# Per-expert scale parameters moved from GpSimd to VectorE, row indices of the gathers and adds read straight from their tables, start-up order rearranged

A Trainium2 kernel in raw Bass, reviewed for correctness before it was run.

## The reference

~~~python
import numpy as np
import jax
import jax.numpy as jnp
def _softmax(x, axis=-1):
    return jax.nn.softmax(x, axis=axis)
def _gelu(x):
    return jax.nn.gelu(x, approximate=True)
def _silu(x):
    return jax.nn.silu(x)
def _sigmoid(x):
    return jax.nn.sigmoid(x)
def _layernorm(x, axis=-1, eps=1e-05):
    m = jnp.mean(x, axis=axis, keepdims=True)
    v = jnp.var(x, axis=axis, keepdims=True)
    return (x - m) / jnp.sqrt(v + eps)
def _scatter_add(tgt, idx, src, axis=0):
    return tgt.at[idx].add(src)
def _segment_sum(src, seg, n):
    return jax.ops.segment_sum(src, seg, n)
kernel_name = 'mk_cond_resid_d1_seqx_r4_8c6c49'
def setup_inputs(seed: int=0):
    np.random.seed(seed)
    _w = jnp.asarray
    def _rec_inputs():
        import jax
        import jax.numpy as jnp
        _rk = jax.random.key(seed)
        x = -0.0002928 + 1 * jax.random.normal(jax.random.fold_in(_rk, 1), (64, 64, 256), jnp.float32)
        _lenS = 64 - jax.random.randint(jax.random.fold_in(_rk, 7), (64,), 0, max(1, 64 // 4) + 1, jnp.int32)
        _lenS2 = 64 - jax.random.randint(jax.random.fold_in(_rk, 8), (64,), 0, max(1, 64 // 4) + 1, jnp.int32)
        cond_256 = -0.106481 + 1.03144 * jax.random.normal(jax.random.fold_in(_rk, 11), (64, 64), jnp.float32)
        return (x, cond_256)
    x, cond_256 = _rec_inputs()
    def _L0_cond_setup():
        import jax, jax.numpy as jnp
        import numpy as np
        TOP_K = 2
        EPS = 1e-06
        B, S, H, G, E, M = (2, 512, 256, 64, 8, 512)
        key = jax.random.key(seed)
        ks = jax.random.split(key, 16)
        s_h = 1.0 / np.sqrt(H)
        s_g = 1.0 / np.sqrt(G)
        s_m = 1.0 / np.sqrt(M)
        return {'x': jax.random.normal(ks[0], (B, S, H), jnp.float32), 'genre_embed': jax.random.normal(ks[1], (B, 1, G), jnp.float32), 'rms_w': jnp.ones((H,), jnp.float32), 'wg_W': jax.random.normal(ks[2], (H, E), jnp.float32) * s_h, 'wg_b': jnp.zeros((E,), jnp.float32), 'gg_W': jax.random.normal(ks[3], (G, E), jnp.float32) * s_g, 'gg_b': jnp.zeros((E,), jnp.float32), 'W1': jax.random.normal(ks[4], (E, H, M), jnp.float32) * s_h, 'b1': jnp.zeros((E, M), jnp.float32), 'W2': jax.random.normal(ks[5], (E, M, M), jnp.float32) * s_m, 'b2': jnp.zeros((E, M), jnp.float32), 'W3': jax.random.normal(ks[6], (E, M, H), jnp.float32) * s_m, 'b3': jnp.zeros((E, H), jnp.float32)}
    _L0_cond_all = _L0_cond_setup()
    _L0_cond_in = {k: v for k, v in _L0_cond_all.items() if k in ('rms_w', 'wg_W', 'wg_b', 'gg_W', 'gg_b', 'W1', 'b1', 'W2', 'b2', 'W3', 'b3')}
    del _L0_cond_all
    return {'x': x, 'cond_256': cond_256, 'L0_cond_rms_w': _L0_cond_in['rms_w'], 'L0_cond_wg_W': _L0_cond_in['wg_W'], 'L0_cond_wg_b': _L0_cond_in['wg_b'], 'L0_cond_gg_W': _L0_cond_in['gg_W'], 'L0_cond_gg_b': _L0_cond_in['gg_b'], 'L0_cond_W1': _L0_cond_in['W1'], 'L0_cond_b1': _L0_cond_in['b1'], 'L0_cond_W2': _L0_cond_in['W2'], 'L0_cond_b2': _L0_cond_in['b2'], 'L0_cond_W3': _L0_cond_in['W3'], 'L0_cond_b3': _L0_cond_in['b3']}
def reference(x, cond_256, L0_cond_rms_w, L0_cond_wg_W, L0_cond_wg_b, L0_cond_gg_W, L0_cond_gg_b, L0_cond_W1, L0_cond_b1, L0_cond_W2, L0_cond_b2, L0_cond_W3, L0_cond_b3):
    import jax
    import jax.numpy as jnp
    def _L0_cond_ref(x, genre_embed, rms_w, wg_W, wg_b, gg_W, gg_b, W1, b1, W2, b2, W3, b3):
        import jax, jax.numpy as jnp
        import numpy as np
        TOP_K = 2
        EPS = 1e-06
        E = W1.shape[0]
        var = jnp.mean(x * x, axis=-1, keepdims=True)
        xn = rms_w * (x * jax.lax.rsqrt(var + EPS))
        gate = xn @ wg_W + wg_b + (genre_embed @ gg_W + gg_b)
        gate_w = jax.nn.softmax(gate, axis=-1)
        topk_w, topk_i = jax.lax.top_k(gate_w, TOP_K)
        cw = jnp.sum(jax.nn.one_hot(topk_i, E, dtype=x.dtype) * topk_w[..., None], axis=-2)
        h1 = jax.nn.relu(jnp.einsum('bsh,ehm->bsem', x, W1) + b1)
        h2 = jax.nn.relu(jnp.einsum('bsem,emn->bsen', h1, W2) + b2)
        out_e = jnp.einsum('bsen,enh->bseh', h2, W3) + b3
        return jnp.einsum('bseh,bse->bsh', out_e, cw)
    x = x + _L0_cond_ref(x, cond_256[:, None, :], L0_cond_rms_w, L0_cond_wg_W, L0_cond_wg_b, L0_cond_gg_W, L0_cond_gg_b, L0_cond_W1, L0_cond_b1, L0_cond_W2, L0_cond_b2, L0_cond_W3, L0_cond_b3)
    return x
_drawn_inputs = setup_inputs
def setup_inputs(seed=0):
    import zlib
    import numpy as np
    out = dict(_drawn_inputs(seed))
    spreads = {'L0_cond_rms_w': (1.0, 0.2),
     'L0_cond_wg_b': (0.0, 0.1),
     'L0_cond_gg_b': (0.0, 0.1),
     'L0_cond_b1': (0.0, 0.32),
     'L0_cond_b2': (0.0, 0.1),
     'L0_cond_b3': (0.0, 0.1)}
    factors = {}
    for name, (base, spread) in spreads.items():
        noise = np.random.default_rng([zlib.crc32(name.encode()), seed]).standard_normal(out[name].shape)
        drawn = base * np.exp(spread * noise) if base else spread * noise
        out[name] = jnp.asarray(drawn.astype(out[name].dtype))
    for name, factor in factors.items():
        out[name] = (out[name] * factor).astype(out[name].dtype)
    return out
~~~

## The kernel before

This version passed the check below.

Parts that the change does not touch are left out, as marked.

~~~python
from contextlib import ExitStack
import concourse.bass as bass
from concourse import mybir
ALU = mybir.AluOpType
ACT = mybir.ActivationFunctionType
AX = mybir.AxisListType
RED = bass.bass_isa.ReduceOp
F32 = mybir.dt.float32
F16 = mybir.dt.float16
I32 = mybir.dt.int32
U32 = mybir.dt.uint32
P = 128
E = 8
H = 256
M = 512
N = 4096
J = N // P
G = 64
KH = H // P
KM = M // P
T = 256
SUB = T // P
MOST = (2 * N - E) // P + E
FULL = 2 * N // T
PAIRS = (MOST - 2 * FULL + 1) // 2
TILES = FULL + PAIRS
COLS = TILES * SUB
NAMES = FULL + 2 * PAIRS
ROW = H + E
RING = 3
BY_PE = 4
CHUNK = 2048
CHUNKS = 2 * E
WE = 2 * CHUNK
W1_AT, W3_AT, W2_AT = 0, KH * M, KH * M + KM * H
STAGES = 3
PRM = 12 + H
TOP_LOG = 15
EPS = 1e-6
FAR = 1 << 20
BATCH = 8
RUN = 4
RUNS = 2 * BATCH // RUN
HALF = CHUNK // 2
SUMS = 5
LEAST = (2 * N // P - E) // 2
FIRST = -(-LEAST // E)
PAIRED_AT = LEAST + 1
AFTER = PAIRED_AT + PAIRS - 1
LAST = TILES - 1
TILE_AT = [*range(LEAST), *range(FULL - 1, LAST), *range(LEAST, FULL - 1), LAST]
assert sorted(TILE_AT) == list(range(TILES))
OWN_EARLY = {PAIRED_AT - 5: (0, 0), PAIRED_AT - 4: (1, 0), PAIRED_AT - 3: (0, 1), PAIRED_AT - 2: (1, 1)}
FRONT = 2
PACE = 3
PLACES = 6
PLACE = [0 if q == CHUNKS - 1 else q % PLACES for q in range(CHUNKS)]
BEFORE = [max([p for p in range(q) if PLACE[p] == PLACE[q]], default=None) for q in range(CHUNKS)]
LOWS_AT, SQUARES_AT, SUMS_AT, HIGHS_AT, PARAMETERS_AT = {1: 2, 2: 3}, {}, {0: 1}, {0: 2, 1: 3}, {0: 1}
for rank in range(FRONT, E):
    begin = PACE * (rank - FRONT)
    SQUARES_AT.update({begin: 2 * rank, begin + 1: 2 * rank + 1})
    SUMS_AT[begin + 2] = rank
    HIGHS_AT.update({begin + 2: 2 * rank, begin + 3: 2 * rank + 1})
    LOWS_AT.update({begin + 3: 2 * rank, begin + 4: 2 * rank + 1})
    PARAMETERS_AT[begin + 3] = rank
    assert begin + 4 <= -(-LEAST * rank // E) - 2
assert max(LOWS_AT) < min(OWN_EARLY)
BATCHES = 2 * J // BATCH
SPAN = 2 * BATCH
LOWS_OF = {q: i for i, q in LOWS_AT.items()}
LOAD_AT = [None if BEFORE[q] is None or BEFORE[q] not in LOWS_OF else LOWS_OF[BEFORE[q]] + 1 for q in range(CHUNKS)]
ROWS_AT = {i: i + RING for i in range(BY_PE - RING, TILES - RING)}
GATHERS_AT = {0: (RING + 1,), 1: (RING + 2,), 2: (RING + 3, RING + 4), **{i: (i + RING + 2,) for i in range(3, TILES - RING - 2)}}
assert [n for at in GATHERS_AT.values() for n in at] == list(range(RING + 1, TILES))
EARLY = 8
OUT_PARTS = 8
OUT_EARLY = 3
WARM_START = 24
WARM_TILES = 16
WARM_LAYER = 24
BIAS, MANT = 127, 23
XT = 4
POWERS = (0, J // 4, J // 2, 3 * J // 4, 7 * J // 8, J)
FLOOR = 1.5 * 2.0 ** 23 * T
FLOOR_P = 1.5 * 2.0 ** 23 * P
QUAD = 4
Q4 = J // 4
def build_moe(nc, x, small_in, cond_in, weights, b3, out):
    x_ext = nc.dram_tensor("x_ext", (N + 1, ROW), F32, kind="Internal").ap()
    with ExitStack() as ctx:
        def sb(name, shape, dt):
            return ctx.enter_context(nc.sbuf_tensor(name, shape, dt))
        def sem(name):
            return ctx.enter_context(nc.semaphore(name))
        w_hi = sb("w_hi", [P, E * WE], F16)
        w_lo = sb("w_lo", [P, E * WE], F16)
        stage = sb("stage", [P, STAGES, CHUNK], F32)
        prm = sb("prm", [P, E, PRM], F32)
        area = sb("area", [P, J * H + RING * SUB * E], F32)
        ident = sb("ident", [P, P], F32)
        tab_from = sb("tab_from", [P, COLS], I32)
        tab_to = sb("tab_to", [P, COLS], I32)
        etile = sb("etile", [P, NAMES], I32)
        order = sb("order", [P, E], I32)
        cfrom = sb("cfrom", [P, RING, SUB], I32)
        cto = sb("cto", [P, RING, SUB], I32)
        cw = sb("cw", [P, RING, SUB], F32)
        cprm = sb("cprm", [P, RING, PRM], F32)
        behind = sb("behind", [P, P], F16)
        ones16 = sb("ones16", [P, P], F16)
        packed = sb("packed", [P, KH + KH * E + 2 * E * KM], F32)
        rmsw = packed[:, 0:KH]
        wg_in = packed[:, KH:KH + KH * E].rearrange("p (k e) -> p k e", k=KH)
        bias_in = packed[:, KH + KH * E:].rearrange("p (e c) -> p e c", e=E)
        at_front = [4 * WE]
# ... lines 117 to 199 left out
        peaks = w_lo[:, 5 * WE:5 * WE + 2 * P].bitcast(F32)
        def unread(first, n):
            return w_hi[:, first:first + n].bitcast(mybir.dt.bfloat16)
        def chunk_scale(q, a):
# ... lines 204 to 223 left out
            return TILE_AT[i] >= FULL
        def pair(i):
            return min(max(0, i - PAIRED_AT), PAIRS - 1)
        def halves_of(i):
            return MOST - SUB * i if i == LAST else SUB
        def two(i):
            return paired(i) and halves_of(i) == SUB
        def pieces_before(i):
            return i + pair(i) + max(0, i - (LAST - 2))
        def by_halves(i):
            return paired(i) or i >= LAST - 2
        def name_at(i, u):
            if paired(i):
                return PAIRED_AT + 2 * pair(i) + u
            return i if i < PAIRED_AT else i + PAIRS + 1
        def parameters_of(i, slot, u):
            return second_parameters(i) if paired(i) and u else cprm[:, slot, :]
        def xt(i):
            return xt_even if i % 2 == 0 else xt_odd
        def by_block(part, k):
            return part.rearrange("p (u k t) -> p k u t", u=SUB, k=KH)[:, k]
        def rows_of(i, a):
            return xr[:, a, :].rearrange("p (u h) -> p u h", u=SUB)[:, 0:halves_of(i)]
        def ej(ap):
            return ap.rearrange("p (j e) -> p e j", e=E)
        def je(ap):
            return ap.rearrange("p (j e) -> p j e", e=E)
        def rows(ap):
            return ap.rearrange("p (e j) -> p e j", e=E)
        def gathered(i):
            return sum(halves_of(n) for n in range(i % RING, i + 1, RING))
        def over_j(ap):
            return ap.unsqueeze(1).to_broadcast([P, J, E])
        def over_e(ap):
            return ap.unsqueeze(2).to_broadcast([P, J, E])
        bank = [ctx.enter_context(nc.psum_tensor(f"bank{b}", [P, 512], F32)) for b in range(5)]
        y_banks = ctx.enter_context(nc.psum_tensor("y_banks", [P, SUB, 512], F32))
        bank += [y_banks[:, u, :] for u in range(SUB)]
        bank.append(ctx.enter_context(nc.psum_tensor("bank7", [P, 512], F32)))
# ... lines 263 to 313 left out
        s_ext = sem("s_ext")
        s_sx = sem("s_sx")
        s_from = sem("s_from")
        s_tab = sem("s_tab")
        s_names = sem("s_names")
        s_pow = sem("s_pow")
        s_sums = sem("s_sums")
        s_rs = sem("s_rs")
        s_own = sem("s_own")
        s_idx = sem("s_idx")
        s_cfrom = sem("s_cfrom")
        s_own1 = sem("s_own1")
        s_own2 = sem("s_own2")
        s_prm = sem("s_prm")
        s_cw = sem("s_cw")
        s_xg = [sem(f"s_xg{s}") for s in range(RING)]
        s_xp = sem("s_xp")
        s_xp0 = sem("s_xp0")
        s_xhi0 = sem("s_xhi0")
        s_xs0 = sem("s_xs0")
# ... lines 334 to 354 left out
        def _(sp):
            for c in range(Q4):
                js = J // Q4
                if c == 1:
                    sp.dma_start(packed[:, :], small_in).then_inc(s_small, 16)
                sp.dma_start(area[:, c * js * H:(c + 1) * js * H],
                             x.rearrange("(p j) h -> p (j h)", p=P)[:, c * js * H:(c + 1) * js * H])\
                  .then_inc(s_x[c], 16)
            for n in range(OUT_PARTS):
                first, size = n * N // OUT_PARTS, N // OUT_PARTS
                at_row = first + (1 if first >= N // 2 else 0)
                sp.dma_start(x_ext[at_row:at_row + size, 0:H], x[first:first + size, :]).then_inc(s_ext, 16)
            sp.dma_start(x_ext[N // 2:N // 2 + 1, 0:H], x[0:1, :]).then_inc(s_ext, 16)
            sp.dma_start(x_ext[N // 2:N // 2 + 1, H:ROW], x[0:1, 0:E]).then_inc(s_ext, 16)
            def copy_out(first, end):
                for n in range(first, end):
                    rows = slice(n * N // OUT_PARTS, (n + 1) * N // OUT_PARTS)
                    sp.dma_start(out[rows, :], x[rows, :]).then_inc(s_out0, 16)
            copy_out(0, OUT_EARLY)
            sp.wait_ge(s_order, 1)
            labels = []
            def b3_rows(e):
                sp.dma_start(prm[:, e, 12:PRM], b3[bass.ds(labels[e], 1), :].to_broadcast([P, H]))\
                  .then_inc(s_b3[e], 16)
            def load(q):
                e = q // 2
# ... lines 381 to 409 left out
        def _(pool):
# ... lines 411 to 418 left out
            link(pool.memset(halves[:, :], -0.5))
            pool.memset(ones16[:, :], 1.0).then_inc(s_const, 1)
            link(pool.memset(ones32[:, :], 1.0))
            link(pool.memset(act_bias[:, 0:1], 1.5 * BIAS))
# ... lines 423 to 426 left out
            pool.iota(rank[:, :], pattern=[[-1, E]], base=E, channel_multiplier=0,
                      allow_small_or_imprecise_dtypes=True).then_inc(s_const, 1)
            def power_of_two(to, exponent, square):
                link(pool.tensor_scalar(exponent, square.bitcast(I32), -0.5 * 2.0 ** -MANT, 1.5 * BIAS,
                                        ALU.mult, ALU.add))
                return pool.tensor_scalar(to.bitcast(I32), exponent, float(TOP_LOG), 2.0 ** MANT, ALU.add, ALU.mult)
            def inverse(to, exponent):
                return pool.tensor_scalar(to.bitcast(I32), exponent, -2.0 ** MANT,
                                          (2.0 * BIAS - TOP_LOG) * 2.0 ** MANT, ALU.mult, ALU.add)
# ... lines 436 to 440 left out
            pool.iota(i_rank[:, :], pattern=[[1, E]], base=0, channel_multiplier=0,
                      allow_small_or_imprecise_dtypes=True).then_inc(s_const, 1)
            pool.iota(i_half[:, :], pattern=[[P, 2 * PAIRS + 1]], base=FULL * T - P, channel_multiplier=0,
                      allow_small_or_imprecise_dtypes=True).then_inc(s_const, 1)
            pool.iota(i_tile[:, 0:LEAST], pattern=[[T, LEAST]], base=0, channel_multiplier=0,
                      allow_small_or_imprecise_dtypes=True)
            pool.iota(i_tile[:, LEAST:PAIRED_AT], pattern=[[T, 1]], base=(FULL - 1) * T, channel_multiplier=0,
                      allow_small_or_imprecise_dtypes=True)
            pool.iota(i_tile[:, PAIRED_AT:PAIRED_AT + 2 * PAIRS], pattern=[[T, PAIRS], [0, 2]], base=FULL * T,
                      channel_multiplier=0, allow_small_or_imprecise_dtypes=True).then_inc(s_const, 1)
            pool.iota(i_tile[:, PAIRED_AT + 2 * PAIRS:], pattern=[[T, NAMES - PAIRED_AT - 2 * PAIRS]], base=LEAST * T,
                      channel_multiplier=0, allow_small_or_imprecise_dtypes=True).then_inc(s_const, 1)
            pool.iota(iota_one, pattern=[[-1, P]], base=0, channel_multiplier=0,
                      allow_small_or_imprecise_dtypes=True).then_inc(s_iota, 1)
            for first, end, base_at in ((0, LEAST, 0), (LEAST, AFTER, (FULL - 1) * T), (AFTER, LAST, LEAST * T),
                                        (LAST, TILES, LAST * T)):
                ins = pool.iota(iota_c[:, first * SUB:end * SUB, :], pattern=[[P, (end - first) * SUB], [0, RUN]],
                                base=base_at, channel_multiplier=0, allow_small_or_imprecise_dtypes=True)
            ins.then_inc(s_iota, 1)
            def parameters(e):
                label = pool.value_load(order[0:1, e:e + 1], min_val=0, max_val=E - 1)
                one, two = bound[:, e, 0:1], bound[:, e, 1:2]
                w1_sq, w2_sq = fsq[:, e, 0:1], fsq[:, e, 2:3]
                pool.wait_ge(s_wsc, e + 1)
                pool.wait_ge(s_b3[e], 16)
                link(pool.tensor_scalar(one, w1_sq, xmax4, None, ALU.mult))
                link(pool.tensor_tensor(one, one, whole[:, bass.ds(label, 1)], ALU.add))
                link(pool.tensor_tensor(two, one, w2_sq, ALU.mult))
                link(pool.tensor_tensor(two, two, whole[:, bass.ds(label + E, 1)], ALU.add))
                link(power_of_two(scale[:, e, 3:5], expo[:, e, 3:5], bound[:, e, :]))
                link(inverse(inv_scale[:, e, :], expo[:, e, :]))
                c1, c2, c3 = (prm[:, e, c:c + 1] for c in range(3))
                s1, s3, s2, sh1, sh2 = (scale[:, e, c:c + 1] for c in range(5))
                inv_s1, inv_s3, inv_s2, inv_sh1, inv_sh2 = (inv_scale[:, e, c:c + 1] for c in range(5))
                pool.tensor_scalar(c1, sh1, inv_sx, None, ALU.mult)
                pool.tensor_tensor(c2, sh2, inv_sh1, ALU.mult)
                pool.tensor_tensor(c3, inv_sh2, inv_s3, ALU.mult)
                for at, sh in ((0, sh1), (KM, sh2)):
                    link(pool.tensor_tensor(prm[:, e, 4 + at:4 + at + KM],
                                            packed[:, bass.ds(label * (2 * KM) + (KH + KH * E + at), KM)],
                                            sh.to_broadcast([P, KM]), ALU.mult))
                pool.tensor_tensor(c1, c1, inv_s1, ALU.mult)
                return pool.tensor_tensor(c2, c2, inv_s2, ALU.mult)
            def inverse_rms(c):
                js = slice(POWERS[c], POWERS[c + 1])
                pool.wait_ge(s_ssq, POWERS[c + 1])
                link(pool.tensor_scalar(var[:, js], ssq[:, js], 1.0 / H, EPS, ALU.mult, ALU.add))
                pool.tensor_tensor(rstd[:, js], var[:, js], halves[:, js], ALU.pow).then_inc(s_pow, 1)
            for c in range(len(POWERS) - 1):
                inverse_rms(c)
            pool.wait_ge(s_small, 2 * 16)
            bsq = bias_sq[:, 0:64].rearrange("p (l e c) -> p l e c", l=2, e=E)
# ... lines 493 to 501 left out
            pool.wait_ge(s_m1, 1)
            pool.tensor_tensor(je(cand_ex), je(gate), over_e(m1), ALU.subtract).then_inc(s_diff, 1)
            pool.wait_ge(s_exp, 1)
            sums, four = je(ex), je(cand_ex)
# ... lines 506 to 508 left out
            pool.wait_ge(s_rs, 1)
            pool.tensor_tensor(je(dense), je(ex), over_e(rs), ALU.mult).then_inc(s_dense, 1)
            pool.wait_ge(s_peak, 1)
            pool.tensor_scalar(xmax4, xmax_all, 4.0, None, ALU.mult)
            link(power_of_two(sx, xexpo, xmax_all))
            link(inverse(inv_sx, xexpo))
            pool.memset(prm[:, :, 3:4], 0.0).then_inc(s_sx, 1)
            def wait_free(i):
                pool.wait_ge(s_xp if i < BY_PE else s_xs, i + 1)
            def copy_columns(to, table, i, signal):
                pool.tensor_copy(to, table[:, bass.ds(i * SUB, SUB)]).then_inc(signal, 1)
            def gather(i, s, rows):
                for u in range(halves_of(i)):
                    pool.indirect_dma_start(
                        out=xg[:, s, u, :], out_offset=None, in_=x_ext,
                        in_offset=bass.IndirectOffsetOnAxis(ap=rows[:, u:u + 1].bitcast(U32), axis=0),
                    ).then_inc(s_xg[s], 16)
            def copy_parameters(i, s):
                experts = []
                if i == FIRST:
                    pool.wait_ge(s_names, 1)
                for u in range(halves_of(i) if paired(i) else 1):
                    e = 0 if i < FIRST else \
                        pool.value_load(etile[0:1, bass.ds(name_at(i, u), 1)], min_val=0, max_val=E - 1)
                    ins = pool.tensor_copy(parameters_of(i, s, u), prm[:, :, :].rearrange("p e c -> p (e c)")
                                           [:, bass.ds(e * PRM, PRM)])
                    experts.append(e)
                ins.then_inc(s_prm, 1)
                return experts
# ... lines 538 to 544 left out
            def add_rows(i, s):
                for u in range(halves_of(i)):
                    if paired(i) and u:
                        pool.wait_ge(s_add, (i * SUB + u) * 16)
                        pool.sem_inc(s_own, 1)
                    if by_halves(i):
                        pool.wait_ge(s_y, 2 * i + 2 + u)
                        pool.sem_inc(s_own, 1)
                    pool.indirect_dma_start(
                        out=out, out_offset=bass.IndirectOffsetOnAxis(ap=cto[:, s, u:u + 1].bitcast(U32), axis=0),
                        in_=yb[:, s, u, :], in_offset=None, bounds_check=N - 1, oob_is_err=False,
                        compute_op=ALU.add,
                    ).then_inc(s_add, 16)
            def gather_into(n):
                s = n % RING
                wait_free(n - RING)
                copy_columns(cfrom[:, s, :], tab_from, n, s_cfrom)
                pool.wait_ge(s_cfrom, n - RING + 1)
                pool.sem_inc(s_own, 1)
                gather(n, s, cfrom[:, s, :])
            def next_parameters(i, s):
                if i + RING == PAIRED_AT:
                    pool.wait_ge(s_wsq, SUMS * E)
                if i + RING < TILES:
                    experts_of.append(copy_parameters(i + RING, s))
            def step(i, s, first=False, late=None, next2=True):
                copy_columns(cto[:, s, :], tab_to, i, s_idx)
                if next2 and i > 1:
                    copy_weights(i + 2, (s + 2) % RING, experts_of[i + 2])
                for n in GATHERS_AT.get(i, ()):
                    gather_into(n)
                pool.wait_ge(s_idx, i + 1)
                if not by_halves(i):
                    pool.wait_ge(s_y, 2 * i + 3)
                    pool.sem_inc(s_own, 1)
                    next_parameters(i, s)
                if first:
                    pool.wait_ge(s_out0, OUT_PARTS * 16)
                else:
                    pool.wait_ge(s_add, i * SUB * 16)
                    pool.sem_inc(s_own, 1)
                add_rows(i, s)
                if by_halves(i):
                    next_parameters(i, s)
                if i < 2:
                    copy_weights(i + 2, (s + 2) % RING, experts_of[i + 2])
                if late is not None:
                    link(parameters(late))
            pool.wait_ge(s_ext, (OUT_PARTS + 4) * 16)
            pool.wait_ge(s_from, 1)
            experts_of = []
            for i in range(RING):
                gather(i, i, tab_from[:, i * SUB:(i + 1) * SUB])
                if i == 0:
                    pool.wait_ge(s_whole, 1)
                    pool.wait_ge(s_order, 1)
                    link(parameters(0))
                    experts_of.append(copy_parameters(0, 0))
            for i in range(1, RING):
                experts_of.append(copy_parameters(i, i))
            for i in range(2):
                copy_weights(i, i, experts_of[i])
            gather_into(RING)
            pool.wait_ge(s_tab, 1)
            for i in range(TILES):
                step(i, i % RING, first=(i == 0), late=PARAMETERS_AT.get(i),
                     next2=i + 2 < TILES)
            pool.wait_ge(s_add, MOST * 16)
        @block.scalar
        def _(act):
            act.dma_start(cond_g[:, :], cond_in).then_inc(s_small, 16)
            for j in range(J):
                if j % 4 == 0:
                    act.wait_ge(s_x[j // 4], 16)
                act.activation(unread(j * H, H), x_sb[:, j, :], ACT.Square,
                               accum_out=ssq[:, j:j + 1]).then_inc(s_ssq, 1)
# ... lines 621 to 640 left out
            def weight_scales(e):
                act.wait_ge(s_sum, e + 1)
                if e == 0:
                    act.activation(whole, ps_whole, ACT.Copy).then_inc(s_whole, 1)
                act.activation(fsq[:, e, :], ps_sums, ACT.Copy)
                link(act.activation(expo[:, e, 0:3], ps_sums.bitcast(I32), ACT.Identity,
# ... lines 647 to 658 left out
            act.wait_ge(s_iota, 1)
            act.activation(iota_r, iota_one.unsqueeze(2).to_broadcast([P, P, BATCH]), ACT.Copy).then_inc(s_spread, 1)
            act.wait_ge(s_norm, 1)
            act.activation(peaks, ident[:, :], ACT.Copy, scale=xmax).then_inc(s_diag, 1)
            act.wait_ge(s_diff, 1)
            act.activation(ex, cand_ex, ACT.Exp).then_inc(s_exp, 1)
# ... lines 665 to 673 left out
            high_parts(1)
            def x_high(i):
                if i == 0:
                    for k, came, signal in ((0, s_xp0, s_xhi0), (1, s_xp, s_xhi)):
# ... lines 678 to 681 left out
                if i < BY_PE:
                    act.wait_ge(s_xp, i + 1)
                    act.activation(xt(i)[:, 0, :], ps_x[:, :], ACT.Copy, scale=sx).then_inc(s_xhi, 1)
                    return
                act.wait_ge(s_xg[i % RING], gathered(i) * 16)
                if i > BY_PE:
                    act.wait_ge(s_xt, (i - BY_PE) * 16)
                act.activation(rows_of(i, 0), xg[:, i % RING, 0:halves_of(i), 0:H], ACT.Copy, scale=sx).then_inc(s_xhi, 1)
            def activate(i, slot, layer):
                if layer == 0:
                    act.wait_ge(s_prm, i + 1)
                done, signal, to = ((s_l1, s_h1f, h1_32), (s_l2, s_h2f, h2_32))[layer]
                if two(i):
                    for u in range(SUB):
                        act.wait_ge(done, 2 * i + u + 1)
                        prm_u = parameters_of(i, slot, u)
                        for m in range(KM):
# ... lines 699 to 702 left out
                            if m % 2:
                                ins.then_inc(signal, 1)
                    return
                for b in range(2):
                    act.wait_ge(done, 2 * i + b + 1)
                    parts, wide = (halves_of(i), P) if paired(i) else (1, T)
                    for a in range(2):
                        m = 2 * b + a
                        for u in range(parts):
                            prm_u = parameters_of(i, slot, u)
                            ins = act.activation(to[:, m * T + u * wide:m * T + (u + 1) * wide],
                                                 ps_h[layer][b][:, a * T + u * wide:a * T + (u + 1) * wide], ACT.Relu,
                                                 bias=prm_u[:, 4 + 4 * layer + m:5 + 4 * layer + m],
                                                 scale=prm_u[:, layer:layer + 1])
                        ins.then_inc(signal, 1)
            def weigh(i, slot):
                act.wait_ge(s_cw, i + 1)
                if i >= RING:
                    act.wait_ge(s_add, (i - RING + 1) * SUB * 16)
                for u in range(halves_of(i)):
                    act.wait_ge(s_y32, pieces_before(i) + 2 + (u if by_halves(i) else 0))
                    act.activation(yb[:, slot, u, :], y32[:, u * H:(u + 1) * H], ACT.Copy,
                                   scale=cw[:, slot, u:u + 1]).then_inc(s_y, 1)
            def step(i, s, squared=None, high=None, next1=True):
                activate(i, s, 1)
                if next1:
# ... lines 729 to 739 left out
                if squared is not None:
                    squares(squared)
                weigh(i, s)
            act.wait_ge(s_from, 1)
            act.wait_ge(s_sx, 1)
            act.sem_inc(s_y, 1)
            x_high(0)
            squares(2)
            activate(0, 0, 0)
            squares(3)
            x_high(1)
            for i in range(TILES):
                step(i, i % RING, squared=SQUARES_AT.get(i), high=HIGHS_AT.get(i), next1=i + 1 < TILES)
        @block.vector
        def _(dve):
            chain = [0]
            def link(ins):
                chain[0] += 1
                ins.then_inc(s_dve, 1)
                dve.wait_ge(s_dve, chain[0])
            def low_parts(q, halves_done=(0, 1)):
                for a in halves_done:
                    at_w = q * CHUNK + a * HALF
# ... lines 763 to 779 left out
            def gates_out(h):
                dve.wait_ge(s_gmm, KH * QUAD * (h + 1))
                dve.tensor_copy(gates_t[:, h, :], bank[4 + h][:, 0:P]).then_inc(s_gts, 1)
            for jq in range(Q4):
                for k in range(KH):
                    u = KH * jq + k
                    dve.wait_ge(s_xtp, u + 1)
                    if u >= XT:
                        dve.wait_ge(s_gmm, u - XT + 1)
                    dve.tensor_copy(xT[:, u % XT, :], bank[u % 4][:, :]).then_inc(s_xts, 1)
                if jq == 0:
                    small_inputs()
# ... lines 792 to 924 left out
            def early_rows():
                dve.wait_ge(s_inv, BATCHES)
                dve.tensor_scalar(tab_from[:, 0:EARLY], ps_early, float(N // 2), None, ALU.add).then_inc(s_from, 1)
            for r in range(2 * J // SPAN):
                later_half_columns(r, between=early_rows if r == 0 else None)
            def tables():
# ... lines 931 to 938 left out
                need(n_code)
                dve.tensor_tensor(tab_to[:, :], code, pad, ALU.add).then_inc(s_tab, 1)
            def x_low(i):
                if i == 0:
                    for k, came, signal in ((0, s_xhi0, s_xs0), (1, s_xhi, s_xs)):
                        dve.wait_ge(came, 1)
                        dve.scalar_tensor_tensor(by_block(xt(0)[:, 1, :], k), ps_x0[k].rearrange("p (u t) -> p u t", u=SUB),
                                                 sx, by_block(xt(0)[:, 0, :], k), ALU.mult, ALU.subtract)\
                            .then_inc(signal, 1)
                    return
                dve.wait_ge(s_xhi, i + 1)
# ... lines 950 to 953 left out
                dve.scalar_tensor_tensor(rows_of(i, 1), xg[:, i % RING, 0:halves_of(i), 0:H], sx, rows_of(i, 0),
                                         ALU.mult, ALU.subtract).then_inc(s_xs, 1)
            def split(i, layer):
                full, half_done, signal = ((s_h1f, s_h1h, s_h1), (s_h2f, s_h2h, s_h2))[layer]
                h, hi, lo = ((h1_32, h1_hi, h1_lo), (h2_32, h2_hi, h2_lo))[layer]
                for b in range(2):
# ... lines 960 to 964 left out
                    dve.wait_ge(half_done, 2 * i + b + 1)
                    dve.tensor_tensor(lo_b, h_b, hi_b, ALU.subtract).then_inc(signal, 1)
            def finish(i, slot):
                dve.wait_ge(s_l3, pieces_before(i) + 1)
# ... lines 969 to 979 left out
            def copy_weights(i, u, layer):
# ... lines 981 to 985 left out
                for part, w in zip(own_weights(u)[layer], (w_hi, w_lo)):
                    ins = dve.tensor_copy(part, w[:, bass.ds(name * WE + first, wide)])
                ins.then_inc(signal, 1)
            def step(i, s, late=None, next1=True, next2=True):
                split(i, 1)
                if next1 and two(i) and two(i + 1):
                    copy_weights(i + 1, 0, 1)
                if next1:
                    split(i + 1, 0)
                if next1 and two(i) and two(i + 1):
                    copy_weights(i + 1, 1, 1)
                if i + 2 < BY_PE:
                    x_low(i + 2)
                if i in ROWS_AT:
                    x_low(ROWS_AT[i])
                if next2 and i + 2 > PAIRED_AT and two(i + 2):
                    for u in range(SUB):
                        copy_weights(i + 2, u, 0)
                if i in OWN_EARLY:
                    copy_weights(PAIRED_AT, *OWN_EARLY[i])
                if i in (AFTER, AFTER + 1):
                    copy_weights(LAST, 0, i - AFTER)
                if late is not None:
                    low_parts(late)
                if by_halves(i):
                    finish_halves(i, s)
                else:
                    finish(i, s)
            dve.wait_ge(s_sx, 1)
            dve.sem_inc(s_y32, 1)
            low_parts(0, (0,))
            x_low(0)
            low_parts(1)
            split(0, 0)
            low_parts(0, (1,))
            x_low(1)
            tables()
            experts_of_tiles()
            for i in range(TILES):
                step(i, i % RING, late=LOWS_AT.get(i),
                     next1=i + 1 < TILES, next2=i + 2 < TILES)
        @block.tensor
        def _(pe):
            def keep_busy(n, operand, unused):
                for _ in range(n):
                    nc.tensor.matmul(unused[:, 0:operand.shape[-1]], operand[:, 0:P], operand, start=True, stop=True)
            def transposes(jq):
# ... lines 1033 to 1055 left out
            def weight_sums(e):
# ... lines 1057 to 1060 left out
                else:
                    pe.wait_ge(s_wsc, e)
                nc.tensor.matmul(ps_sums, ones32[:, :], wsq[:, e, 0:3], start=True, stop=True).then_inc(s_sum, 1)
            pe.wait_ge(s_const, 1)
            keep_busy(WARM_START, ones16[:, :], bank[7])
            pe.wait_ge(s_cid, 1)
            transposes(0)
            for jq in range(1, Q4):
                transposes(jq)
                if jq == 1:
                    pe.wait_ge(s_wgs, 1)
                    nc.tensor.matmul(ps_genre, cond_s, ggw_s, start=True, stop=True).then_inc(s_genre, 1)
                gates(jq - 1)
                if jq == QUAD + 1:
# ... lines 1075 to 1077 left out
            pe.wait_ge(s_diag, 1)
            nc.tensor.matmul(ps_peaks, ones32[:, :], peaks, start=True, stop=True).then_inc(s_peaks, 1)
            pe.wait_ge(s_const, 7)
            pe.wait_ge(s_sel, 1)
            nc.tensor.matmul(ps_behind, behind[:, :], rowtot, start=True, stop=True)
            nc.tensor.matmul(ps_total, ones16[:, :], rowtot, start=True, stop=True).then_inc(s_cnt, 1)
            for b in range(BATCHES):
                pe.wait_ge(s_hot, b + 1)
# ... lines 1086 to 1124 left out
            def halves_of_layer(own, chunks, parts, banks, signal, copied, ready):
                hi, lo = parts
                for u in range(SUB):
                    pe.wait_ge(copied[0], copied[1] + u)
                    pe.wait_ge(*ready[u])
                    for m in range(KM):
                        for k in range(chunks):
                            at_own = k * M + m * P
                            for n, xp in enumerate((hi, lo, hi)):
                                ins = nc.tensor.matmul(
                                    banks[u][:, m * P:(m + 1) * P], own[u][(0, 0, 1)[n]][:, at_own:at_own + P],
                                    chunk_of(xp, chunks, k, u), start=(k == 0 and n == 0), stop=(k == chunks - 1 and n == 2))
                    ins.then_inc(signal, 1)
            def products(w, wide, own, first, chunks, parts, banks, m, ks):
                hi, lo = parts
                for k in ks:
# ... lines 1141 to 1156 left out
            def layer1(i, w):
                if i == 0:
                    pe.wait_ge(s_low, 1)
                else:
                    wait_lows(pe, 2 * min(i * E // LEAST, E - 1) + 1)
                came = (s_xs, i + 1) if i < BY_PE else (s_xt, (i - BY_PE + 1) * 16)
                if i > 0:
# ... lines 1164 to 1186 left out
            def layer2(i, w):
# ... lines 1188 to 1195 left out
                    pe.wait_ge(*copied)
                tile = (w[0], halves_of(i) * P, own and own[0], W2_AT, KM, (h1_hi, h1_lo), ps_h[1])
                early, late = (0, 1), (2, 3)
                pe.wait_ge(s_h1, 2 * i + 1)
                products(*tile, 0, early)
                products(*tile, 2, early)
                pe.wait_ge(s_h1, 2 * i + 2)
                products(*tile, 0, late)
                products(*tile, 1, early + late).then_inc(s_l2, 1)
                if i == 0:
                    transpose_x(1, 1, 1)
                products(*tile, 2, late)
                products(*tile, 3, early + late).then_inc(s_l2, 1)
            def layer3_pair(i, w):
                pe.wait_ge(s_y32, pieces_before(i) + 1)
                for u in range(SUB):
                    pe.wait_ge(s_h2, 2 * i + 1 + u)
                    for k in range(KM):
                        cols = slice(k * T + u * P, k * T + (u + 1) * P)
                        for n, (hp, wp) in enumerate(((h2_hi, w_hi), (h2_hi, w_lo), (h2_lo, w_hi))):
# ... lines 1216 to 1219 left out
            def layer3(i, w):
# ... lines 1221 to 1223 left out
                for part in range(2):
                    pe.wait_ge(s_h2, 2 * i + 1 + part)
                    for u in range(halves_of(i)):
# ... lines 1227 to 1232 left out
                        if part and (by_halves(i) or u == SUB - 1):
                            ins.then_inc(s_l3, 1)
            def step(i, s, turn, sums=None, next1=True):
                w = weights_at(i)
                layer2(i, w)
# ... lines 1238 to 1245 left out
                else:
                    layer3(i, w)
                if i == 0:
                    transpose_x(i + 2, (s + 2) % RING, turn + (s + 2) // RING + 1)
            keep_busy(WARM_TILES, ones16[:, :], bank[2])
            pe.wait_ge(s_from, 1)
            transpose_x(0, 0, 1)
            keep_busy(WARM_LAYER, ones16[:, :], bank[2])
            layer1(0, weights_at(0))
            keep_busy(WARM_LAYER, ones16[:, :], bank[2])
            for i in range(TILES):
                step(i, i % RING, i // RING, sums=SUMS_AT.get(i), next1=i + 1 < TILES)
def kernel(x, cond_256, L0_cond_rms_w, L0_cond_wg_W, L0_cond_wg_b, L0_cond_gg_W, L0_cond_gg_b,
           L0_cond_W1, L0_cond_b1, L0_cond_W2, L0_cond_b2, L0_cond_W3, L0_cond_b3):
    import numpy as np
    import concourse.bacc as bacc
    from concourse.bass_utils import run_bass_kernel_spmd
    def chunked(w):
        return w.reshape(w.shape[0] // P, P, w.shape[1]).transpose(1, 0, 2).reshape(P, -1)
# ... lines 1265 to 1284 left out
    args = [nc.dram_tensor(f"in_{name}", a.shape, F32, kind="ExternalInput").ap() for name, a in arrays.items()]
    out = nc.dram_tensor("out", (N, H), F32, kind="ExternalOutput").ap()
# ... lines 1287 to 1290 left out
~~~

## The change

The change shortens the GpSimd queue. VectorE now computes each expert's power-of-two scales and scaled biases and signals GpSimd through `s_params`. The row gathers and the accumulating stores take their indices directly from `tab_from` and `tab_to`, so the staging copies `cfrom` and `cto` and their semaphores disappear. The start is also reordered: tile 1 is transposed before the tile loop, its split comes earlier, `experts_of_tiles` moves into step 0, and the low parts of chunks 2 and 3 move one step earlier.

~~~diff
--- before.py
+++ after.py
@@ -55,9 +55,9 @@
 PACE = 3
 PLACES = 6
 PLACE = [0 if q == CHUNKS - 1 else q % PLACES for q in range(CHUNKS)]
 BEFORE = [max([p for p in range(q) if PLACE[p] == PLACE[q]], default=None) for q in range(CHUNKS)]
-LOWS_AT, SQUARES_AT, SUMS_AT, HIGHS_AT, PARAMETERS_AT = {1: 2, 2: 3}, {}, {0: 1}, {0: 2, 1: 3}, {0: 1}
+LOWS_AT, SQUARES_AT, SUMS_AT, HIGHS_AT, PARAMETERS_AT = {0: 2, 1: 3}, {}, {0: 1}, {0: 2, 1: 3}, {0: 1}
 for rank in range(FRONT, E):
     begin = PACE * (rank - FRONT)
     SQUARES_AT.update({begin: 2 * rank, begin + 1: 2 * rank + 1})
     SUMS_AT[begin + 2] = rank
@@ -83,8 +83,9 @@
 XT = 4
 POWERS = (0, J // 4, J // 2, 3 * J // 4, 7 * J // 8, J)
 FLOOR = 1.5 * 2.0 ** 23 * T
 FLOOR_P = 1.5 * 2.0 ** 23 * P
+WHOLE = 1.5 * 2.0 ** 23
 QUAD = 4
 Q4 = J // 4
 def build_moe(nc, x, small_in, cond_in, weights, b3, out):
     x_ext = nc.dram_tensor("x_ext", (N + 1, ROW), F32, kind="Internal").ap()
@@ -102,10 +103,8 @@
         tab_from = sb("tab_from", [P, COLS], I32)
         tab_to = sb("tab_to", [P, COLS], I32)
         etile = sb("etile", [P, NAMES], I32)
         order = sb("order", [P, E], I32)
-        cfrom = sb("cfrom", [P, RING, SUB], I32)
-        cto = sb("cto", [P, RING, SUB], I32)
         cw = sb("cw", [P, RING, SUB], F32)
         cprm = sb("cprm", [P, RING, PRM], F32)
         behind = sb("behind", [P, P], F16)
         ones16 = sb("ones16", [P, P], F16)
@@ -229,8 +228,10 @@
         def two(i):
             return paired(i) and halves_of(i) == SUB
         def pieces_before(i):
             return i + pair(i) + max(0, i - (LAST - 2))
+        def last_rank(i):
+            return 0 if i < FIRST else min(i * E // LEAST, E - 1)
         def by_halves(i):
             return paired(i) or i >= LAST - 2
         def name_at(i, u):
             if paired(i):
@@ -319,10 +320,9 @@
         s_pow = sem("s_pow")
         s_sums = sem("s_sums")
         s_rs = sem("s_rs")
         s_own = sem("s_own")
-        s_idx = sem("s_idx")
-        s_cfrom = sem("s_cfrom")
+        s_params = sem("s_params")
         s_own1 = sem("s_own1")
         s_own2 = sem("s_own2")
         s_prm = sem("s_prm")
         s_cw = sem("s_cw")
@@ -456,32 +456,8 @@
                                         (LAST, TILES, LAST * T)):
                 ins = pool.iota(iota_c[:, first * SUB:end * SUB, :], pattern=[[P, (end - first) * SUB], [0, RUN]],
                                 base=base_at, channel_multiplier=0, allow_small_or_imprecise_dtypes=True)
             ins.then_inc(s_iota, 1)
-            def parameters(e):
-                label = pool.value_load(order[0:1, e:e + 1], min_val=0, max_val=E - 1)
-                one, two = bound[:, e, 0:1], bound[:, e, 1:2]
-                w1_sq, w2_sq = fsq[:, e, 0:1], fsq[:, e, 2:3]
-                pool.wait_ge(s_wsc, e + 1)
-                pool.wait_ge(s_b3[e], 16)
-                link(pool.tensor_scalar(one, w1_sq, xmax4, None, ALU.mult))
-                link(pool.tensor_tensor(one, one, whole[:, bass.ds(label, 1)], ALU.add))
-                link(pool.tensor_tensor(two, one, w2_sq, ALU.mult))
-                link(pool.tensor_tensor(two, two, whole[:, bass.ds(label + E, 1)], ALU.add))
-                link(power_of_two(scale[:, e, 3:5], expo[:, e, 3:5], bound[:, e, :]))
-                link(inverse(inv_scale[:, e, :], expo[:, e, :]))
-                c1, c2, c3 = (prm[:, e, c:c + 1] for c in range(3))
-                s1, s3, s2, sh1, sh2 = (scale[:, e, c:c + 1] for c in range(5))
-                inv_s1, inv_s3, inv_s2, inv_sh1, inv_sh2 = (inv_scale[:, e, c:c + 1] for c in range(5))
-                pool.tensor_scalar(c1, sh1, inv_sx, None, ALU.mult)
-                pool.tensor_tensor(c2, sh2, inv_sh1, ALU.mult)
-                pool.tensor_tensor(c3, inv_sh2, inv_s3, ALU.mult)
-                for at, sh in ((0, sh1), (KM, sh2)):
-                    link(pool.tensor_tensor(prm[:, e, 4 + at:4 + at + KM],
-                                            packed[:, bass.ds(label * (2 * KM) + (KH + KH * E + at), KM)],
-                                            sh.to_broadcast([P, KM]), ALU.mult))
-                pool.tensor_tensor(c1, c1, inv_s1, ALU.mult)
-                return pool.tensor_tensor(c2, c2, inv_s2, ALU.mult)
             def inverse_rms(c):
                 js = slice(POWERS[c], POWERS[c + 1])
                 pool.wait_ge(s_ssq, POWERS[c + 1])
                 link(pool.tensor_scalar(var[:, js], ssq[:, js], 1.0 / H, EPS, ALU.mult, ALU.add))
@@ -514,18 +490,19 @@
             link(inverse(inv_sx, xexpo))
             pool.memset(prm[:, :, 3:4], 0.0).then_inc(s_sx, 1)
             def wait_free(i):
                 pool.wait_ge(s_xp if i < BY_PE else s_xs, i + 1)
-            def copy_columns(to, table, i, signal):
-                pool.tensor_copy(to, table[:, bass.ds(i * SUB, SUB)]).then_inc(signal, 1)
-            def gather(i, s, rows):
+            def gather(i):
+                s = i % RING
                 for u in range(halves_of(i)):
+                    rows = tab_from[:, i * SUB + u:i * SUB + u + 1]
                     pool.indirect_dma_start(
                         out=xg[:, s, u, :], out_offset=None, in_=x_ext,
-                        in_offset=bass.IndirectOffsetOnAxis(ap=rows[:, u:u + 1].bitcast(U32), axis=0),
+                        in_offset=bass.IndirectOffsetOnAxis(ap=rows.bitcast(U32), axis=0),
                     ).then_inc(s_xg[s], 16)
             def copy_parameters(i, s):
                 experts = []
+                pool.wait_ge(s_params, last_rank(i) + 1)
                 if i == FIRST:
                     pool.wait_ge(s_names, 1)
                 for u in range(halves_of(i) if paired(i) else 1):
                     e = 0 if i < FIRST else \
@@ -550,31 +527,27 @@
                     if by_halves(i):
                         pool.wait_ge(s_y, 2 * i + 2 + u)
                         pool.sem_inc(s_own, 1)
                     pool.indirect_dma_start(
-                        out=out, out_offset=bass.IndirectOffsetOnAxis(ap=cto[:, s, u:u + 1].bitcast(U32), axis=0),
+                        out=out, out_offset=bass.IndirectOffsetOnAxis(
+                            ap=tab_to[:, i * SUB + u:i * SUB + u + 1].bitcast(U32), axis=0),
                         in_=yb[:, s, u, :], in_offset=None, bounds_check=N - 1, oob_is_err=False,
                         compute_op=ALU.add,
                     ).then_inc(s_add, 16)
             def gather_into(n):
-                s = n % RING
                 wait_free(n - RING)
-                copy_columns(cfrom[:, s, :], tab_from, n, s_cfrom)
-                pool.wait_ge(s_cfrom, n - RING + 1)
                 pool.sem_inc(s_own, 1)
-                gather(n, s, cfrom[:, s, :])
+                gather(n)
             def next_parameters(i, s):
                 if i + RING == PAIRED_AT:
                     pool.wait_ge(s_wsq, SUMS * E)
                 if i + RING < TILES:
                     experts_of.append(copy_parameters(i + RING, s))
-            def step(i, s, first=False, late=None, next2=True):
-                copy_columns(cto[:, s, :], tab_to, i, s_idx)
+            def step(i, s, first=False, next2=True):
                 if next2 and i > 1:
                     copy_weights(i + 2, (s + 2) % RING, experts_of[i + 2])
                 for n in GATHERS_AT.get(i, ()):
                     gather_into(n)
-                pool.wait_ge(s_idx, i + 1)
                 if not by_halves(i):
                     pool.wait_ge(s_y, 2 * i + 3)
                     pool.sem_inc(s_own, 1)
                     next_parameters(i, s)
@@ -587,29 +560,24 @@
                 if by_halves(i):
                     next_parameters(i, s)
                 if i < 2:
                     copy_weights(i + 2, (s + 2) % RING, experts_of[i + 2])
-                if late is not None:
-                    link(parameters(late))
             pool.wait_ge(s_ext, (OUT_PARTS + 4) * 16)
             pool.wait_ge(s_from, 1)
             experts_of = []
             for i in range(RING):
-                gather(i, i, tab_from[:, i * SUB:(i + 1) * SUB])
-                if i == 0:
-                    pool.wait_ge(s_whole, 1)
-                    pool.wait_ge(s_order, 1)
-                    link(parameters(0))
+                if i == RING - 1:
                     experts_of.append(copy_parameters(0, 0))
+                gather(i)
+            pool.wait_ge(s_order, 1)
             for i in range(1, RING):
                 experts_of.append(copy_parameters(i, i))
             for i in range(2):
                 copy_weights(i, i, experts_of[i])
             gather_into(RING)
             pool.wait_ge(s_tab, 1)
             for i in range(TILES):
-                step(i, i % RING, first=(i == 0), late=PARAMETERS_AT.get(i),
-                     next2=i + 2 < TILES)
+                step(i, i % RING, first=(i == 0), next2=i + 2 < TILES)
             pool.wait_ge(s_add, MOST * 16)
         @block.scalar
         def _(act):
             act.dma_start(cond_g[:, :], cond_in).then_inc(s_small, 16)
@@ -745,10 +713,10 @@
             act.sem_inc(s_y, 1)
             x_high(0)
             squares(2)
             activate(0, 0, 0)
+            x_high(1)
             squares(3)
-            x_high(1)
             for i in range(TILES):
                 step(i, i % RING, squared=SQUARES_AT.get(i), high=HIGHS_AT.get(i), next1=i + 1 < TILES)
         @block.vector
         def _(dve):
@@ -991,8 +959,10 @@
                 if next1 and two(i) and two(i + 1):
                     copy_weights(i + 1, 0, 1)
                 if next1:
                     split(i + 1, 0)
+                if i == 0:
+                    experts_of_tiles()
                 if next1 and two(i) and two(i + 1):
                     copy_weights(i + 1, 1, 1)
                 if i + 2 < BY_PE:
                     x_low(i + 2)
@@ -1004,24 +974,57 @@
                 if i in OWN_EARLY:
                     copy_weights(PAIRED_AT, *OWN_EARLY[i])
                 if i in (AFTER, AFTER + 1):
                     copy_weights(LAST, 0, i - AFTER)
-                if late is not None:
+                if late is not None and i >= FRONT:
                     low_parts(late)
                 if by_halves(i):
                     finish_halves(i, s)
                 else:
                     finish(i, s)
+                if late is not None and i < FRONT:
+                    low_parts(late)
+                if i in PARAMETERS_AT:
+                    parameters(PARAMETERS_AT[i], label_of(PARAMETERS_AT[i]))
+            def label_of(e):
+                return dve.value_load(order[0:1, e:e + 1], min_val=0, max_val=E - 1)
+            def parameters(e, label):
+                one, two = bound[:, e, 0:1], bound[:, e, 1:2]
+                w1_sq, w2_sq = fsq[:, e, 0:1], fsq[:, e, 2:3]
+                c1, c2, c3 = (prm[:, e, c:c + 1] for c in range(3))
+                s1, s3, s2, sh1, sh2 = (scale[:, e, c:c + 1] for c in range(5))
+                inv_s1, inv_s3, inv_s2, inv_sh1, inv_sh2 = (inv_scale[:, e, c:c + 1] for c in range(5))
+                dve.wait_ge(s_wsc, e + 1)
+                dve.wait_ge(s_whole, 1)
+                dve.wait_ge(s_b3[e], 16)
+                link(dve.scalar_tensor_tensor(one, w1_sq, xmax4, whole[:, bass.ds(label, 1)], ALU.mult, ALU.add))
+                link(dve.scalar_tensor_tensor(two, one, w2_sq, whole[:, bass.ds(label + E, 1)], ALU.mult, ALU.add))
+                link(dve.tensor_scalar(bound[:, e, :], bound[:, e, :].bitcast(I32), -0.5 * 2.0 ** -MANT, 1.5 * BIAS,
+                                       ALU.mult, ALU.add))
+                link(dve.tensor_scalar(expo[:, e, 3:5], bound[:, e, :], WHOLE, WHOLE, ALU.add, ALU.subtract))
+                dve.tensor_scalar(scale[:, e, 3:5].bitcast(I32), expo[:, e, 3:5], float(TOP_LOG), 2.0 ** MANT,
+                                  ALU.add, ALU.mult)
+                link(dve.tensor_scalar(inv_scale[:, e, :].bitcast(I32), expo[:, e, :], -2.0 ** MANT,
+                                       (2.0 * BIAS - TOP_LOG) * 2.0 ** MANT, ALU.mult, ALU.add))
+                dve.scalar_tensor_tensor(c1, sh1, inv_sx, inv_s1, ALU.mult, ALU.mult)
+                dve.scalar_tensor_tensor(c2, sh2, inv_sh1, inv_s2, ALU.mult, ALU.mult)
+                dve.tensor_tensor(c3, inv_sh2, inv_s3, ALU.mult)
+                for at, sh in ((0, sh1), (KM, sh2)):
+                    ins = dve.tensor_tensor(prm[:, e, 4 + at:4 + at + KM],
+                                            packed[:, bass.ds(label * (2 * KM) + (KH + KH * E + at), KM)],
+                                            sh.to_broadcast([P, KM]), ALU.mult)
+                ins.then_inc(s_params, 1)
             dve.wait_ge(s_sx, 1)
             dve.sem_inc(s_y32, 1)
+            first_label = label_of(0)
             low_parts(0, (0,))
+            parameters(0, first_label)
             x_low(0)
             low_parts(1)
             split(0, 0)
+            x_low(1)
             low_parts(0, (1,))
-            x_low(1)
             tables()
-            experts_of_tiles()
             for i in range(TILES):
                 step(i, i % RING, late=LOWS_AT.get(i),
                      next1=i + 1 < TILES, next2=i + 2 < TILES)
         @block.tensor
@@ -1201,10 +1204,8 @@
                 products(*tile, 2, early)
                 pe.wait_ge(s_h1, 2 * i + 2)
                 products(*tile, 0, late)
                 products(*tile, 1, early + late).then_inc(s_l2, 1)
-                if i == 0:
-                    transpose_x(1, 1, 1)
                 products(*tile, 2, late)
                 products(*tile, 3, early + late).then_inc(s_l2, 1)
             def layer3_pair(i, w):
                 pe.wait_ge(s_y32, pieces_before(i) + 1)
@@ -1251,9 +1252,10 @@
             pe.wait_ge(s_from, 1)
             transpose_x(0, 0, 1)
             keep_busy(WARM_LAYER, ones16[:, :], bank[2])
             layer1(0, weights_at(0))
-            keep_busy(WARM_LAYER, ones16[:, :], bank[2])
+            keep_busy(WARM_TILES, ones16[:, :], bank[2])
+            transpose_x(1, 1, 1)
             for i in range(TILES):
                 step(i, i % RING, i // RING, sums=SUMS_AT.get(i), next1=i + 1 < TILES)
 def kernel(x, cond_256, L0_cond_rms_w, L0_cond_wg_W, L0_cond_wg_b, L0_cond_gg_W, L0_cond_gg_b,
            L0_cond_W1, L0_cond_b1, L0_cond_W2, L0_cond_b2, L0_cond_W3, L0_cond_b3):
~~~

## The check

The check is the build for the chip, then a run in the instruction-level simulator with its race detector on. The run must end, and the outputs must be finite and agree with the reference within bounds. The ways it can end:

A. it passes
B. a data race: two accesses to the same memory (SBUF, PSUM or DRAM) that nothing orders, a PSUM bank conflict among them
C. a semaphore race: a wait that different increments can meet, or an increment or clear that is not ordered with a wait and can change what the wait sees
D. deadlock or hang: instructions wait on each other for ever, whether the build finds the cycle, the simulator stops, or the run times out
E. NaN or inf turns up in an output or on the way
F. wrong values: finite, but they differ from the reference by more than the check allows
G. a read of memory that was never written or still holds another tile's data, or an access out of bounds
H. the build refuses the kernel: no space, an operand or instruction that the hardware rules do not allow, or a check of the builder such as low-precision accumulation
I. the chip stops the program with an error

## The review, before the run

Constants: LEAST=28, FIRST=4, FULL=32, PAIRS=4, TILES=36, RING=3. The paired tiles are 29, 30, 31 and 35.

**`s_params` counts.** VectorE calls `parameters` for rank 0 before the loop. Ranks 1 to 7 follow at the ends of steps 0, 3, 6, 9, 12, 15 and 18. GpSimd waits for `last_rank(i) + 1` when copying tile i, which happens in its step i-3.
- Tile 4 needs 2 in step 1, tile 7 needs 3 in step 4, and tile 11 needs 4 in step 8.
- Tile 14 needs 5 in step 11, tile 18 needs 6 in step 15, tile 21 needs 7 in step 18, and tile 25 needs 8 in step 22.
- Each producer step is earlier. VectorE step k needs GpSimd only up to about step k-2, so there is no cycle.

**Inputs of `parameters`.** `fsq`, `expo` and `scale` come under `s_wsc`, `whole` under `s_whole`, and the b3 row under `s_b3[e]`. `xmax4` and `inv_sx` come under `s_sx`. The unlinked `scale` write is covered by the linked `inv_scale` write behind it on the same in-order engine. `order` appears to be settled well before `label_of(0)`, although its producer is not shown.

**Numerics.** `WHOLE` rounds 127 - L/2 to an integer. The products and conversions match the old GpSimd sequence, and (exp+15)·2^23 fits int32. The in-place `bound` update uses identical addresses.

**Start-up order.** `transpose_x(1,1,1)` follows `layer1(0)`, then come `x_high(1)` and `x_low(1)`. None of them waits on something behind itself. `low_parts(0,(1,))` stays behind `low_parts(1)`, so the order of `s_low` increments is kept. Loads of chunks 8 and 9 move to steps 1 and 2, after the lows of chunks 2 and 3. `s_names` is raised in step 0 and first needed by GpSimd in step 1.

**Tables.** `gather_into(3)` reads columns 6 and 7, inside `EARLY`=8. Later gathers and adds follow `s_tab`. In the code shown, the tables are not rewritten after that.

**Reuse of `xg`, the place of least trust.** GpSimd's `copy_weights(n)` takes the gate weight of tile n out of the extra columns of `xg` into `cw`. A gather writes the full ROW of the same slot.
- At step i≥3 the code runs `copy_weights(i + 2, (s + 2) % RING, …)` and then `gather_into(i + 5)`. Since (i+5)%3 = (i+2)%3, the gather overwrites exactly the slot that the copy has just been told to read.
- Before the loop, `copy_weights(0)` is followed by `gather_into(3)`, which also uses slot 0.
- The remaining wait is `wait_free(n - RING)`, on `s_xp` or `s_xs`. It proves that PE, or ACT and VectorE, have finished with the row data. At the counts asked for, neither wait depends on the `s_cw` increment of that slot's copy. ACT waits for `s_cw` only in `weigh`, much later.
- GpSimd's latest `s_y` wait, in step i-1, proves only that tile i-1 was weighed, so it covers `s_cw` up to i, not i+3.

The old code put `copy_columns(cfrom…)` after the weight copy and waited on `s_cfrom` before issuing the gather. GpSimd finishes in order, so that wait also proved the weight copy done. With it gone, `pool.sem_inc(s_own, 1)` is waited on by nobody.

The Trainium skill's GPSIMD Engine Reference says that consecutive Pool instructions are no barrier between the Q7 cores. Its PSUM page says that a sequencer waits for earlier instructions to be dispatched, not completed. The DMA write can therefore be unordered against the copy's read. The pervasive `link` calls also suggest that the detector does not accept program order as completion.

Two things could save it. The unseen body of `copy_weights` may wait on its own `s_cw`. The detector may also treat a GpSimd-issued DMA as following earlier GpSimd compute. The values would probably still be right in simulated time.

**Other risks.** `experts_of_tiles` now runs beside `layer3(0)`, so an aliased temporary could be hit. Nothing shown says that one is.

Chances: A 33%, B 53%, C 2%, D 4%, E 1%, F 3%, G 2%, H 2%, I 0%.

Forecast: B.

## The result

The version failed with a data race.

~~~text
RaceCondition: Single-core race (core 0)
WRITE(area) without proper synchronization with prior op READ(area) which is Pool instruction #66, but this WRITE is only synchronized with Pool instructions through #56. The current op is SDMA packets on SWDGE queue 0 (qPoolDynamic) engines 0,1,2,3,4,5,6,7,8,9,10,11,12,13,14,15 (#6 on engine 0).
Prior Instruction I-534 :  PL TensorCopy out=[dt.float32@cw_set:[[6, 128], [1, 2]]] in=[dt.float32@area_set:R[Pool_tmp_539][[8240, 128], [264, 2]]]  update:S[s_cw]++1
Current Instruction I-562 :  PL DMACopy out=[dt.float32@area_set+4096:[[8240, 128], [1, 264]]] in=[dt.float32@x_ext_set:[[264, 4097], [1, 264]], dt.uint32@tab_from_set+6:[[72, 128], [1, 1]], R[Pool_last_index_560]] queue=qPoolDynamic mode=Copy oob_is_err=True cce_op=AluOpType.bypass single_packet=False ant_dge_precooked=False  update:S[s_xg0]+=16
~~~

## The repair

A later version passed the same check. Against the failing version:

~~~diff
--- before.py
+++ after.py
@@ -529,18 +529,19 @@
                         pool.sem_inc(s_own, 1)
                     pool.indirect_dma_start(
                         out=out, out_offset=bass.IndirectOffsetOnAxis(
                             ap=tab_to[:, i * SUB + u:i * SUB + u + 1].bitcast(U32), axis=0),
                         in_=yb[:, s, u, :], in_offset=None, bounds_check=N - 1, oob_is_err=False,
                         compute_op=ALU.add,
                     ).then_inc(s_add, 16)
             def gather_into(n):
                 wait_free(n - RING)
+                pool.wait_ge(s_cw, n - RING + 1)
                 pool.sem_inc(s_own, 1)
                 gather(n)
             def next_parameters(i, s):
                 if i + RING == PAIRED_AT:
                     pool.wait_ge(s_wsq, SUMS * E)
                 if i + RING < TILES:
                     experts_of.append(copy_parameters(i + RING, s))
             def step(i, s, first=False, next2=True):
                 if next2 and i > 1:
~~~

## Why

**The fault.** Two GpSimd operations touch the same bytes of `area`, and the change removed the only wait that ordered them. The first is the small copy made by `copy_weights`, which reads two gate weights per partition out of a gathered slot into `cw`. The second is a later gather, which writes the full row of that slot through `xg`.

The message can be placed by its offsets.

- The prior instruction writes `cw_set:[[6, 128], [1, 2]]` with no offset, so it fills slot 0 of `cw`. Its read `[264, 2]` takes one element from each of two rows of ROW = 264. It carries `update:S[s_cw]++1`.
- The current instruction takes its indices from `tab_from_set+6`. Column 6 is `i * SUB + u` with i = 3 and u = 0, and it updates `s_xg0`, the semaphore of slot 0.

So the writer is `gather(3)`, called from `gather_into(RING)` before the tile loop. Before that point GpSimd has issued only `copy_weights(0)` and `copy_weights(1)`, and only tile 0 uses slot 0. The reader is therefore `copy_weights(0)`.

In code order GpSimd now does this:

1. `copy_weights(i, i, experts_of[i])` for i = 0 and 1.
2. `gather_into(3)`, whose wait is `wait_free(0)`, that is `s_xp` at 1 or more.
3. The indirect DMA into slot 0.

`s_xp` speaks for the use of tile 0's rows and not for the copy into `cw`. The detector finds the DMA ordered behind Pool instructions only up to #56, while the copy is #66.

The version before had this order by way of another copy. `gather_into` first ran `copy_columns(cfrom[:, s, :], tab_from, n, s_cfrom)`, then `pool.wait_ge(s_cfrom, n - RING + 1)`. That copy stood behind `copy_weights` on the same queue, so its completion also covered the weight copy. Reading `tab_from` directly made the staging copy needless for the indices, and the completion wait went with it.

**The repair.** The single added line is `pool.wait_ge(s_cw, n - RING + 1)`. `s_cw` is raised by the copy itself, and the copies are issued in tile order, so a count of n-2 means that tiles 0 to n-3 have been copied. Tile n-3 is the previous user of the slot. For n = 3 the wait asks for 1, which is `copy_weights(0)`.

The wait cannot block for ever on a copy behind it:

- Step 0 gathers tile 4 and needs 2, both issued before the loop.
- Step 1 gathers tile 5 and needs 3. The third copy is at the end of step 0.
- Step 2 gathers tiles 6 and 7 and needs 4 and 5. The fifth copy, of tile 4, stands just before in the same step.
- Step i from 3 on gathers tile i+5 and needs i+3, which is the copy of tile i+2 just issued.

This cures the race and does not merely silence the check, because the DMA is now issued after the reader has completed. The repaired version differs by nothing else and passed. So the move of `parameters` to VectorE, the direct use of `tab_to`, the loss of `s_idx` and the new start-up order did not cause this failure and stand up to the check.

**Not settled.** Only one report is printed. By the code the same hole recurs in the loop, for instance in step 3 with `copy_weights(5)` and `gather(8)`, but no report shows it. Which earlier wait yields #56 is not shown, nor is what `s_own` contributes. Whether the simulated values were wrong is not shown either.

## On a chip

Whether it would do harm is not settled here: the Trainium skill's GPSIMD Engine Reference says that completion of a Pool instruction does not hold back the next one and that the eight cores are not synchronised with each other, but nothing shown says that the gather could overwrite gate weights before a slow core has read them. The window, if there is one, is probably narrow, since the copy moves two elements per partition and the skill's DMA page puts the first byte of a GpSimd-issued DMA at about 1 µs. No chip run is shown.

## The review in hindsight

The review was right in both letter and place. The deciding step was to ask what the deleted wait had proved besides its own purpose: "GpSimd finishes in order, so that wait also proved the weight copy done." It then matched slots, and its pre-loop case, "`copy_weights(0)` is followed by `gather_into(3)`, which also uses slot 0", is the very pair the tool printed. It also checked that the waits on `s_xp` and `s_xs` do not depend on the `s_cw` increment of that copy.

There are two small flaws. It gave the loop case only for "step i≥3", although step 2 has it too: `copy_weights(4)` reads slot 1 and `gather_into(7)`, in the same step, writes slot 1. It also stated that `s_own` "is waited on by nobody", which is more than the printed lines can show.

## What to carry to other kernels

When a staging copy and its semaphore wait are removed, list everything that the wait covered, including earlier compute instructions on the same queue that it proved complete by being behind them. Program order on GpSimd does not order a compute read before a DMA that the same engine issues: before the DMA reuses the buffer, have GpSimd wait or drain so that the read is known complete, for instance wait on the reader's own completion semaphore or on that of a later compute instruction on the same queue. For a reused slot, check that a free-wait covers each reader, since a wait that covers the row data need not cover a second reader of other columns. Then count the new wait over every trip to see that the increment it needs is already issued.
